# A change to a kernel

A Trainium2 kernel in raw Bass. Each change is traced through the code before it is run; then its result is given, and at the end why.

## The inputs

From the reference program:

~~~python
kernel_name = 'mk_hybrid_d1_jaxref_r8_5ee010'
~~~

The reference program's inputs, by name, type and shape:

~~~text
L0_attn_a_tokens: float32 [8, 256, 128]
L0_attn_a_Wq: float32 [128, 256]
L0_attn_a_Wkv: float32 [128, 1280]
L0_attn_a_Wout: float32 [1024, 128]
L0_attn_b_W: float32 [32, 128]
L0_attn_b_b: float32 [32]
L0_ffn_gate_w: float32 [32, 128]
L0_ffn_expert_gate: float32 [32, 64, 128]
L0_ffn_expert_up: float32 [32, 64, 128]
L0_ffn_expert_down: float32 [32, 128, 64]
L0_ffn_shared_gate_w: float32 [64, 128]
L0_ffn_shared_up_w: float32 [64, 128]
L0_ffn_shared_down_w: float32 [128, 64]
~~~

## The kernel

This version passes the check below. Parts that the changes do not touch are left out, as marked.

~~~python
from contextlib import ExitStack
import numpy as np
import concourse.bass as bass
from concourse import mybir
F32 = mybir.dt.float32
F32R = mybir.dt.float32r
I32 = mybir.dt.int32
ALU = mybir.AluOpType
ACT = mybir.ActivationFunctionType
AX = mybir.AxisListType
P = 128
B, L, D = 8, 256, 128
T = B * L
NT = T // P
H, DK, DV = 16, 16, 64
SLOT = 32
HG = P // SLOT
NG = H // HG
NS = B * NG
E, I, TOPK, NGRP, TOPG = 32, 64, 8, 8, 4
# ... lines 21 to 33 left out
QK = H * DK
WQ_G, WK_G, W_QK, W_V = 0, NG * P, 2 * NG * P, 2 * NG * P + 2 * QK
WA = W_V + H * DV
WG0, WU0, WD0, WS0 = 0, NE * P, 2 * NE * P, 3 * NE * P
WF = WS0 + P
WSD = WF
PIECES = 32
# ... lines 41 to 57 left out
def attention_turns(turns):
    order = [("xT", 0)]
    def coming(n, *names):
# ... lines 61 to 82 stand in the diff
def expert_turns(turns):
    for u in range(NU + 1):
        if u + 1 < NU:
            turns.add(MB, "px", u + 1)
            turns.add(MB, "pl", u + 1)
# ... lines 88 to 99 left out
    at, last = {}, {}
# ... lines 101 to 106 left out
def after(engine, semaphore, count):
    if count <= 0:
        return
    engine.wait_ge(semaphore, count)
def hybrid_layer(nc, x_in, wa_in, wo_in, wb_in, bb_in, gw_in, wf_in, sd_in, band, wdram, out):
# ... lines 112 to 115 left out
    with ExitStack() as ctx:
        def sb(name, shape, dt=F32):
            return ctx.enter_context(nc.sbuf_tensor(name, shape, dt))
# ... lines 119 to 131 left out
        wfl = sb("wfl", [P, WF + P], F32R)
# ... lines 133 to 143 left out
        xnp = sb("xnp", [P, CT, P])
# ... lines 145 to 162 left out
        PS = ctx.enter_context(nc.psum_tensor("PS", [P, 8, 512], F32))
        Z = Sems(ctx, nc, "full0 full5 full6 full7 free0 free5 free6 free7")
        ld = Sems(ctx, nc, "in_x0 in_x in_wv in_wq in_wo in_wf0 in_wf1 in_sd in_gw in_wb in_bb zeroed")
        cs = Sems(ctx, nc, "id0 id half rid rbit low ind0 ind rm rf sel fpad zero sel1 sdz wah wal wfh wfl sdh sdl shz")
        A = Sems(ctx, nc, "stats mv ve rstd xn xTh vraw sqv n2v n2q nm rr vi vc vp qkh S relu a av Oc sqO "
                          "sr n th nmx rec f1 ff fhi f")
        F = Sems(ctx, nc, "p_stats p_mv p_ve p_nm p_rstd p_sh p_xn p_x32 p_xl p_th p_sc p_gs p_g8 p_gr p_gm p_gsel p_ms p_m8 p_mr "
                          "p_ws p_wsel p_winv p_comb wput bc0 bc1 bc2 bc3 G U silu t h hh hl dn oT")
        M = Sems(ctx, nc, "m_stats m_mv m_ve m_nm m_rstd m_sh m_xn m_mx m_ls m_e m_es m_er m_w m_put m_get m_bs2")
        fin_out = ctx.enter_context(nc.semaphore("out_written"))
        def full(*job):
            bank, k = turns.at[job]
            return Z(f"full{bank}"), k
        def freed(*job):
            bank, k = turns.at[job]
            return Z(f"free{bank}"), k
        def bank_of(*job):
            return turns.at[job][0]
        def free_of(*job):
            return Z(f"free{turns.at[job][0]}")
        with ExitStack() as att:
            def ab(name, shape, dt=F32):
# ... lines 185 to 193 stand in the diff
            qkh = ab("qkh", [P, NG, 2 * L], F32R)
            ql = ab("ql", [P, NG, L], F32R)
            kst = ab("kst", [P, NG, L], F32R)
            rl = ab("rl", [P, 2, 2, 2 * L])
            aT = ab("aT", [P, 2, HG, 2 * L])
            Osb = ab("Osb", [P, 2, NG, 2 * L])
            sqO = ab("sqO", [P, NG, 2 * L])
            OTs = ab("OTs", [P, NG, 2 * L])
            n2T = ab("n2T", [P, L])
            n2 = ab("n2", [P, 3, 2, 3 * H])
            nm = ab("nm", [P, 3, 2, 3 * H])
            rr = ab("rr", [P, 3, 2, 2 * H])
            vi = ab("vi", [P, 2, H])
            vc = ab("vc", [P, 2, H])
            n2o = ab("n2o", [P, 2, H])
            sr = ab("sr", [P, 2, H])
            nn = ab("nn", [P, 2, H])
            nmx = ab("nmx", [P, 2, H])
            rec = ab("rec", [P, 2, H])
            f1 = ab("f1", [P, 2, H])
# ... lines 214 to 224 stand in the diff
                return rest.enter_context(nc.sbuf_tensor(name, shape, dt))
            wbc0 = rb("wbc0", [P, NE, CH])
            sil = rb("sil", [P, 2, CH])
# ... lines 228 to 261 left out
            return X[:, tile * D:(tile + n) * D]
        def pair(u, p):
            return u * NP + p
# ... lines 265 to 272 stand in the diff
            sp.dma_start(wb[:, :], wb_in).then_inc(ld("in_wb"), 16)
            sp.dma_start(bb[:, :], bb_in.partition_broadcast(P)).then_inc(ld("in_bb"), 16)
            sp.dma_start(sdr[:, :], sd_in).then_inc(ld("in_sd"), 16)
            def weight_piece(k):
                after(sp, cs("wfl"), k - 1)
                sp.dma_start(wfs[:, k % 2, :], wf_in[:, k * PC:(k + 1) * PC]).then_inc(ld(f"in_wf{k % 2}"), 16)
            weight_piece(0)
            weight_piece(1)
            sp.wait_ge(cs("zero"), 1)
            for t in range(NT):
                sp.dma_start(band_rows[:, t, :], zero[:, :]).then_inc(ld("zeroed"), 16)
            for k in range(2, PIECES):
                weight_piece(k)
            def spread_weights(u):
                sp.wait_ge(*freed("pc", u))
                for k in range(4):
                    after(sp, F(f"bc{k}"), 32 * (u - 1))
                sp.dma_start(wdram[u % 2, :, :], wTs[:, :]).then_inc(F("wput"), 16)
# ... lines 291 to 297 stand in the diff
                for k in range(4):
                    for m in range(2):
                        sp.dma_start(wbc[u % 2][m * I:(m + 1) * I, 4 * k:4 * k + 4, :],
                                     rows[m, 4 * k:4 * k + 4, :].partition_broadcast(I)).then_inc(F(f"bc{k}"), 16)
            def store(c):
                sp.wait_ge(*freed("fo", NC + c))
                sp.dma_start(out_tiles[:, c * CT:(c + 1) * CT, :],
# ... lines 305 to 312 left out
            sp.wait_ge(fin_out, 16 * NC)
        @block.gpsimd
        def _(pool):
# ... lines 316 to 348 left out
            def output_norms(q):
# ... lines 350 to 354 left out
                g.tensor_tensor(nn[:, :, :], sr[:, :, :], rr[:, q % 3, :, 0:H], ALU.mult).then_inc(A("n"), 1)
# ... lines 356 to 365 left out
            def prep_low(u):
                pool.wait_ge(*freed("px", u))
                g.tensor_tensor(fxl[u % 2][:, :], x32[:, :], fxh[u % 2][:, :].bitcast(F32), ALU.subtract).then_inc(F("p_xl"), 1)
# ... lines 369 to 372 left out
            for b in range(B):
                if b + 2 < B:
                    inverse_deviation(b + 2)
                if b:
                    output_norms(b - 1)
                if b + 1 < B:
# ... lines 379 to 386 stand in the diff
                after(pool, M("m_xn"), CT * c)
                g.tensor_scalar(mve[:, :], mmv[:, :, 1], LN_EPS, None, ALU.add).then_inc(M("m_ve"), 1)
                g.tensor_scalar(mnmean[:, :], mmv[:, :, 0], -1.0, None, ALU.mult).then_inc(M("m_nm"), 1)
# ... lines 390 to 394 left out
            def hidden_low(u, p):
                n = pair(u, p)
                pool.wait_ge(F("hh"), n + 1)
                if p < NE:
                    after(pool, F("dn"), n - RING + 1)
                    g.tensor_tensor(hl[:, n % RING, :], hb[:, n % RING, :], hh[:, n % RING, :].bitcast(F32),
                                    ALU.subtract).then_inc(F("hl"), 1)
                else:
                    after(pool, F("dn"), pair(u - 1, NE) + 1)
                    g.tensor_tensor(hls[0:I, :], hb[0:I, n % RING, :], hhs[0:I, :].bitcast(F32),
                                    ALU.subtract).then_inc(F("hl"), 1)
# ... lines 406 to 415 left out
                        mix_deviation(u - 1)
                    if p == 13 and u + 2 < NU:
                        prep_deviation(u + 2)
# ... lines 419 to 431 stand in the diff
                s.activation(v[:, n % 2, t, k * 512:(k + 1) * 512], PS[:, bank_of("v", n, t, k), :],
                             ACT.Copy).then_inc(free_of("v", n, t, k), 1)
            def square_values(n, t):
                act.wait_ge(*freed("v", n, t, 0))
                act.wait_ge(*freed("v", n, t, 1))
                after(act, A("n2v"), 2 * n + t)
# ... lines 438 to 445 stand in the diff
                s.activation(qkh[:, g, :], PS[:, bank_of("g", n, g), :], ACT.Copy).then_inc(A("qkh"), 1)
            def relu(i):
                if i >= NS:
                    return
                for f in range(2):
                    act.wait_ge(A("S"), 2 * i + f + 1)
                    after(act, A("a"), 2 * (i - 1) + f + 1)
                    s.activation(rl[:, f, :, :], PS[:, S0 + 2 * f:S0 + 2 * f + 2, :], ACT.Relu).then_inc(A("relu"), 1)
            def keep_output(i):
                b, g = divmod(i, NG)
                act.wait_ge(A("av"), i + 1)
                if b >= 2:
                    act.wait_ge(*freed("F", b - 2, g))
                s.activation(Osb[:, b % 2, g, :], PS[:, O0, :], ACT.Copy).then_inc(A("Oc"), 1)
                if b >= 1:
                    act.wait_ge(*full("nb", b - 1))
                s.activation(sqO[:, g, :], PS[:, O0, :], ACT.Square).then_inc(A("sqO"), 1)
            def keep_norms(q):
                act.wait_ge(*full("nb", q))
                if q:
                    act.wait_ge(*full("nt", q - 1))
                s.activation(n2T[:, :], PS[:, bank_of("nb", q), 0:L], ACT.Copy).then_inc(free_of("nb", q), 1)
            def keep_factors(q):
                act.wait_ge(*full("ft", q))
                if q:
                    act.wait_ge(*full("F", q - 1, NG - 1))
                s.activation(FT[:, :], PS[:, bank_of("ft", q), 0:L], ACT.Copy).then_inc(free_of("ft", q), 1)
            def tanh_norms(q):
                act.wait_ge(A("n"), q + 1)
                s.activation(th[:, :, :], nn[:, :, :], ACT.Tanh).then_inc(A("th"), 1)
            def weight_high(k):
                act.wait_ge(ld(f"in_wf{k % 2}"), 16 * (k // 2 + 1))
# ... lines 478 to 484 stand in the diff
            def prep_tokens(u):
                act.wait_ge(*full("px", u))
                after(act, F("p_xl"), u)
                if u:
                    act.wait_ge(*full("pl", u - 1))
                s.activation(x32[:, :], PS[:, bank_of("px", u), :], ACT.Copy).then_inc(F("p_x32"), 1)
                s.activation(fxh[u % 2][:, :], PS[:, bank_of("px", u), :], ACT.Copy).then_inc(free_of("px", u), 1)
            def prep_scores(u):
                act.wait_ge(*full("pl", u))
                s.activation(th0[:, :], PS[:, bank_of("pl", u), 0:CT * E], ACT.Tanh, scale=0.5).then_inc(free_of("pl", u), 1)
                act.wait_ge(*freed("pl", u))
                after(act, F("p_ms"), u)
                s.activation(sc[:, :], th0[:, :], ACT.Copy, bias=0.5, scale=0.5).then_inc(F("p_sc"), 1)
            def prep_weights(u):
                act.wait_ge(*full("pc", u))
# ... lines 500 to 521 stand in the diff
                keep_output(NG * b)
                if more:
                    keep_values(n, 0, 0)
# ... lines 525 to 527 left out
                weight_high(NG * b)
                relu(NG * b + 2)
                if more:
# ... lines 531 to 569 stand in the diff
                rows = P if p < NE else I
                after(act, F("h"), n - 1)
                s.activation(sil[0:rows, n % 2, :], PS[0:rows, G0 + n % 2, :], ACT.Silu).then_inc(F("silu"), 1)
            def hidden_high(u, p):
                n = pair(u, p)
                act.wait_ge(F("h"), n + 1)
                if p < NE:
                    after(act, F("dn"), n - RING + 1)
                    s.activation(hh[:, n % RING, :], hb[:, n % RING, :], ACT.Copy).then_inc(F("hh"), 1)
                else:
                    after(act, F("dn"), pair(u - 1, NE) + 1)
                    s.activation(hhs[0:I, :], hb[0:I, n % RING, :], ACT.Copy).then_inc(F("hh"), 1)
            def keep_sum(u):
                act.wait_ge(F("dn"), pair(u, NE) + 1)
                if u:
                    act.wait_ge(*full("fo", u - 1))
                s.activation(oT[:, :], PS[:, D0, :], ACT.Copy).then_inc(F("oT"), 1)
            def mix_normalise(c):
                act.wait_ge(M("m_sh"), c + 1)
                if c >= 2:
                    act.wait_ge(*full("mo", c - 2))
# ... lines 591 to 593 left out
            def mix_put(c):
                act.wait_ge(M("m_w"), c + 1)
                act.wait_ge(ld("zeroed"), 16 * NT)
# ... lines 597 to 663 left out
        def _(dve):
            v_ = nc.vector
            dve.wait_ge(cs("rid"), 1)
            v_.tensor_scalar(rowbit[:, :], rowid[:, :], DK, None, ALU.bitwise_and).then_inc(cs("rbit"), 1)
            dve.wait_ge(cs("rbit"), 1)
            v_.tensor_scalar(lowrows[:, :], rowbit[:, :], -1.0 / DK, None, ALU.mult).then_inc(cs("low"), 1)
# ... lines 670 to 676 left out
            def token_stats(r):
                if r == 1:
                    dve.wait_ge(ld("in_x"), 16)
# ... lines 680 to 685 left out
            def normalise(r):
                dve.wait_ge(A("rstd"), r + 1)
                if r:
                    dve.wait_ge(*full("xT", r - 1))
                for t in range(2):
                    v_.tensor_scalar(xnA[:, t, :], Xt(2 * r + t), mvA[:, t, 0:1], rsA[:, t:t + 1],
# ... lines 692 to 698 stand in the diff
                v_.tensor_reduce(n2[:, n % 3, t, 2 * H:3 * H], sqv[:, :].rearrange("p (h d) -> p h d", d=DV),
# ... lines 700 to 706 stand in the diff
                dve.wait_ge(A("n2q"), 2 * n + t + 1)
                v_.tensor_scalar(nm[:, n % 3, t, :], n2[:, n % 3, t, :], NORM_EPS * NORM_EPS, None, ALU.max).then_inc(A("nm"), 1)
                dve.wait_ge(A("nm"), 2 * n + t + 1)
                v_.reciprocal(rr[:, n % 3, t, :], nm[:, n % 3, t, 0:2 * H]).then_inc(A("rr"), 1)
            def group_low(n, g):
                bank = bank_of("g", n, g)
                dve.wait_ge(A("qkh"), NG * n + g + 1)
                v_.tensor_tensor(ql[:, g, :], PS[:, bank, 0:L], qkh[:, g, 0:L].bitcast(F32), ALU.subtract)
                v_.scalar_tensor_tensor(kst[:, g, :], qkh[:, g, L:2 * L].bitcast(F32), lowrows[:, 0:1],
                                        PS[:, bank, L:2 * L], ALU.mult, ALU.add).then_inc(free_of("g", n, g), 1)
            def squares(i):
                if i >= NS:
                    return
                for f in range(2):
                    dve.wait_ge(A("relu"), 2 * i + f + 1)
                    after(dve, A("av"), i - 1)
                    v_.scalar_tensor_tensor(aT[:, i % 2, 2 * f:2 * f + 2, :], PS[:, S0 + 2 * f:S0 + 2 * f + 2, :], 0.0,
                                            rl[:, f, :, :], ALU.max, ALU.mult).then_inc(A("a"), 1)
            def gather_norms(q):
                dve.wait_ge(*full("nt", q))
                after(dve, A("sr"), q)
                n2i = PS[:, bank_of("nt", q), 0:2 * P].rearrange("p (i c x) -> p i c x", i=2, c=NG)
                v_.tensor_copy(n2o[:, :, :].rearrange("p i (c x) -> p i c x", c=NG), n2i[:, :, :, 0:HG]).then_inc(
                    free_of("nt", q), 1)
            def output_factors(q):
# ... lines 732 to 745 left out
                high, low = slots[:, :, :, 0:HG], slots[:, :, :, HG:2 * HG]
# ... lines 747 to 749 left out
            def scale_output(q, g):
                dve.wait_ge(*full("F", q, g))
                if q:
                    dve.wait_ge(*full("y", q - 1, 1))
                dve.wait_ge(A("Oc"), NG * q + g + 1)
                v_.tensor_tensor(OTs[:, g, :], Osb[:, q % 2, g, :], PS[:, bank_of("F", q, g), :],
                                 ALU.mult).then_inc(free_of("F", q, g), 1)
            def add_attention(q, it):
                dve.wait_ge(*full("y", q, it))
                v_.tensor_tensor(Xt(2 * q + it), Xt(2 * q + it), PS[:, bank_of("y", q, it), 0:P], ALU.add).then_inc(
                    free_of("y", q, it), 1)
            def weight_low(k):
                dve.wait_ge(cs("wfh"), k + 1)
                v_.tensor_tensor(wfl[:, k * PC:(k + 1) * PC], wfs[:, k % 2, :], wfh[:, k * PC:(k + 1) * PC].bitcast(F32),
                                 ALU.subtract).then_inc(cs("wfl"), 1)
            def prep_stats(u):
# ... lines 766 to 775 left out
            def group_scores(u):
                dve.wait_ge(F("p_sc"), u + 1)
                v_.tensor_reduce(gs[:, :, 0:NGRP], sc[:, :].rearrange("p (t g e) -> p t g e", t=CT, e=EPG), AX.X,
                                 ALU.add).then_inc(F("p_gs"), 1)
                dve.wait_ge(F("p_gs"), u + 1)
                for t in range(CT):
                    v_.max(g8[:, t, :], gs[:, t, 0:NGRP]).then_inc(F("p_g8"), 1)
            def choose_groups(u):
                dve.wait_ge(F("p_g8"), CT * (u + 1))
                v_.tensor_copy(gr[:, :, 0:TOPG], g8[:, :, 0:TOPG]).then_inc(F("p_gr"), 1)
                dve.wait_ge(F("p_gr"), u + 1)
                for t in range(CT):
                    v_.match_replace(gm[:, t, :], gr[:, t, :], gs[:, t, :], -1.0).then_inc(F("p_gm"), 1)
            def mask_scores(u):
# ... lines 790 to 799 left out
            def choose_experts(u):
                dve.wait_ge(F("p_m8"), CT * (u + 1))
                for t in range(CT):
                    v_.match_replace(mr[:, t, :], m8[:, t, :], ms[:, t, :], 0.0).then_inc(F("p_mr"), 1)
                v_.tensor_reduce(ws[:, :], m8[:, :, :], AX.X, ALU.add).then_inc(F("p_ws"), 1)
            def combine(u):
                dve.wait_ge(F("p_mr"), CT * (u + 1))
                v_.tensor_tensor(wsel[:, :, :], ms[:, :, :], mr[:, :, :], ALU.subtract).then_inc(F("p_wsel"), 1)
# ... lines 808 to 811 left out
                if u:
                    dve.wait_ge(*full("pc", u - 1))
# ... lines 814 to 819 left out
            v_.memset(wfh[I:P, WSD:WSD + P].bitcast(F32), 0.0).then_inc(cs("sdz"), 1)
            v_.memset(wfl[I:P, WSD:WSD + P].bitcast(F32), 0.0).then_inc(cs("sdz"), 1)
            dve.wait_ge(ld("in_x0"), 16)
# ... lines 823 to 902 stand in the diff
                if p < NE:
                    bank = up_bank[u, p][0]
# ... lines 905 to 908 left out
                    after(dve, F("hl"), n - RING + 1)
# ... lines 910 to 914 left out
            def add_experts(u):
                c = u % NC
                dve.wait_ge(*full("fo", u))
                v_.tensor_tensor(Xt(c * CT, CT), Xt(c * CT, CT), PS[:, bank_of("fo", u), :], ALU.add).then_inc(
                    free_of("fo", u), 1)
            def mix_stats(c):
                dve.wait_ge(*freed("fo", c))
# ... lines 922 to 927 left out
            def mix_logits(c):
# ... lines 929 to 935 left out
                v_.tensor_tensor(ls[:, :, :], lb[:, :, :], mx[:, :].unsqueeze(2).to_broadcast([P, CT, K]),
                                 ALU.subtract).then_inc(M("m_ls"), 1)
# ... lines 938 to 946 left out
            def mix_halo(c):
                dve.wait_ge(*full("mu", c))
                if c:
                    dve.wait_ge(*full("mo", c - 1))
                v_.tensor_copy(bs2[:, :, :], PS[0:K, bank_of("mu", c), 0:CT // 2 * P].rearrange("p (t l) -> p t l", l=P)).then_inc(
                    free_of("mu", c), 1)
            def add_mix(c):
                dve.wait_ge(*full("mo", c))
                v_.tensor_tensor(Xt(c * CT, CT), Xt(c * CT, CT), PS[:, bank_of("mo", c), :], ALU.add).then_inc(
                    free_of("mo", c), 1)
            for u in range(NU):
                first = u == 0
                for p in range(NP):
                    hidden(u, p)
                    if first:
                        if p == 0:
# ... lines 963 to 969 stand in the diff
                        if p == 8:
                            scale_output(B - 1, 0)
                            scale_output(B - 1, 1)
# ... lines 973 to 979 stand in the diff
                    if 2 <= u < NC + 2:
                        if p == 0:
# ... lines 982 to 1007 left out
        def _(pe):
            def mm(o, w, m, start, stop):
                return nc.tensor.matmul(o, w, m, start=start, stop=stop)
            def split3(o, wh_, wl_, mh_, ml_, start=True, stop=True):
                mm(o, wh_, mh_, start, False)
                mm(o, wh_, ml_, False, False)
                return mm(o, wl_, mh_, False, stop)
            filled = {MB: 0, W2: 0, W0: 0, W1: 0}
            def turn(*job):
# ... lines 1017 to 1019 left out
                after(pe, Z(f"free{bank}"), k - 1)
                return bank, Z(f"full{bank}")
            def transpose_tokens(n):
                pe.wait_ge(A("xn"), 2 * (n + 1))
                bank, done = turn("xT", n)
                for t in range(2):
                    last = nc.tensor.transpose(PS[:, bank, t * P:(t + 1) * P], xnA[:, t, :], ident[:, :])
# ... lines 1027 to 1033 stand in the diff
            def pairs(n, t):
                bank, done = turn("qk", n, t)
                by_token(n, t, W_QK, bank).then_inc(done, 1)
            def group(n, g):
                bank, done = turn("g", n, g)
# ... lines 1039 to 1045 stand in the diff
                    return
                b, g = divmod(i, NG)
                pe.wait_ge(*freed("g", b, g))
                after(pe, A("a"), 2 * i)
# ... lines 1050 to 1078 left out
            def transpose_norms(q):
                pe.wait_ge(*freed("nb", q))
                bank, done = turn("nt", q)
                for it in range(2):
                    last = nc.tensor.transpose(PS[:, bank, it * P:(it + 1) * P], n2T[:, it * P:(it + 1) * P], ident[:, :])
                last.then_inc(done, 1)
# ... lines 1085 to 1090 left out
            def spread_factors(q, g):
                pe.wait_ge(*freed("ft", q))
                bank, done = turn("F", q, g)
                rows = slice(SLOT * g, SLOT * (g + 1))
                for s in range(2):
                    last = mm(PS[:, bank, s * L:(s + 1) * L], sel[rows, s, :], FT[rows, :], True, True)
                last.then_inc(done, 1)
            def project(q, it):
                for g in range(NG):
                    pe.wait_ge(*freed("F", q, g))
                bank, done = turn("y", q, it)
                nk = H * DV // P
                for k in range(nk):
                    last = mm(PS[:, bank, 0:P], OTs[:, k // 2, (k % 2) * L + it * P:(k % 2) * L + (it + 1) * P], wout[:, k, :],
                              k == 0, k == nk - 1)
                last.then_inc(done, 1)
            def prep_transpose(u):
                pe.wait_ge(F("p_xn"), CT * (u + 1))
                bank, done = turn("px", u)
                for t in range(CT):
                    last = nc.tensor.transpose(PS[:, bank, t * P:(t + 1) * P], xnp[:, t, :], ident[:, :])
                last.then_inc(done, 1)
            def prep_logits(u):
                pe.wait_ge(F("p_x32"), u + 1)
                bank, done = turn("pl", u)
                for t in range(CT):
                    last = mm(PS[:, bank, t * E:(t + 1) * E], x32[:, t * P:(t + 1) * P], gw[:, :], True, True)
                last.then_inc(done, 1)
            def prep_combine(u):
                pe.wait_ge(F("p_comb"), u + 1)
                bank, done = turn("pc", u)
                for t in range(CT):
                    last = nc.tensor.transpose(PS[0:E, bank, t * P:(t + 1) * P], comb[:, t, :], ident[:, :])
# ... lines 1124 to 1140 stand in the diff
            pe.wait_ge(ld("in_gw"), 16)
            for b in range(B):
# ... lines 1143 to 1148 stand in the diff
                    pairs(n, 1)
                attend(NG * b)
                if more:
                    values(n, 0, 0)
                    values(n, 0, 1)
# ... lines 1154 to 1191 stand in the diff
                after(pe, F("silu"), n - 1)
                if n >= 2 and (n - 2) % NP == NE:
                    pe.wait_ge(F("h"), n - 1)
                if p == NE:
                    cols = slice(WS0, WS0 + P)
                    split3(PS[:, G0 + n % 2, :], wfh[:, cols], wfl[:, cols], xh_, xl_).then_inc(F("G"), 1)
                    return
                cols = slice(WG0 + p * P, WG0 + (p + 1) * P)
                split3(PS[:, G0 + n % 2, :], wfh[:, cols], wfl[:, cols], xh_, xl_).then_inc(F("G"), 1)
# ... lines 1201 to 1203 left out
                if u == 0 and p == 1:
                    pe.wait_ge(A("sqO"), NS)
                if bank == W0 and used is None:
                    pe.wait_ge(Z(f"free{W0}"), turns.count[W0])
                cols = slice(WU0 + p * P, WU0 + (p + 1) * P)
                split3(PS[:, bank, :], wfh[:, cols], wfl[:, cols], xh_, xl_).then_inc(F("U"), 1)
            def down(u, p):
# ... lines 1211 to 1216 left out
                if p < NE:
                    cols = slice(WD0 + p * P, WD0 + (p + 1) * P)
                    split3(PS[:, D0, :], wfh[:, cols], wfl[:, cols], hh[:, n % RING, :], hl[:, n % RING, :],
                           start=p == 0, stop=False).then_inc(F("dn"), 1)
                else:
                    cols = slice(WSD, WSD + P)
# ... lines 1223 to 1253 left out
            def mix_apply(c):
                pe.wait_ge(*freed("mb", c))
                pe.wait_ge(*freed("mu", c))
# ... lines 1257 to 1263 left out
            pe.wait_ge(A("a"), 2 * NS)
            pe.wait_ge(cs("wfl"), PIECES)
            pe.wait_ge(cs("sdl"), 1)
            pe.wait_ge(cs("sdz"), 2)
            pe.wait_ge(ld("in_wb"), 16)
            for u in range(NU):
                pe.wait_ge(F("p_xl"), u + 1)
                first = u == 0
                for p in range(NP):
# ... lines 1273 to 1276 left out
                        pe.wait_ge(cs("shz"), 2)
                    gate_up(u, p)
                    if p == LAG:
# ... lines 1280 to 1290 stand in the diff
                        if p == 8:
                            spread_factors(B - 1, 0)
                            spread_factors(B - 1, 1)
                        if p == 9:
                            spread_factors(B - 1, 2)
                            spread_factors(B - 1, 3)
                        if p in (10, 11):
                            project(B - 1, p - 10)
# ... lines 1299 to 1322 left out
def layout(L0_attn_a_tokens, L0_attn_a_Wq, L0_attn_a_Wkv, L0_attn_a_Wout, L0_attn_b_W, L0_attn_b_b, L0_ffn_gate_w,
# ... lines 1324 to 1332 left out
    wa = np.concatenate([q_twice, k_twice, wq, wk.reshape(D, H * DK), wv.reshape(D, H * DV)], axis=1)
# ... lines 1334 to 1361 left out
~~~

## The check

Each version is built for the chip and then run in the instruction-level simulator with its race detector on. The run must end, and the outputs must be finite and agree with the reference within bounds. A version can fail by a data race, a semaphore race, a deadlock, NaN or inf, wrong values, a read of memory that it has not written, or a refusal by the build. The simulator fills memory that was never written with NaN and refuses most reads of bytes that still belong to an earlier tile.

## Change 1, to the kernel above

~~~diff
--- before.py
+++ after.py
@@ -61,22 +61,21 @@
         return list(names) if n < B else []
     def late(q, *names):
         return list(names) if q >= 0 else []
-    order += [("qk", 0, 0), ("qk", 0, 1), ("v", 0, 0, 0), ("v", 0, 0, 1), ("v", 0, 1, 0), ("v", 0, 1, 1)]
-    order += [("g", 0, g) for g in range(NG)] + [("xT", 1)]
+    order += [("g", 0, g) for g in range(NG)] + [("xT", 1), ("qk", 0, 0), ("qk", 0, 1)]
+    order += [("v", 0, 0, 0), ("v", 0, 0, 1), ("v", 0, 1, 0), ("v", 0, 1, 1)]
     for b in range(B):
         n, q, r = b + 1, b - 1, b - 2
-        last = b == B - 1
+        order += late(r, ("F", r, 2), ("F", r, 3)) + ([("pl", 0)] if b == B - 1 else [])
         order += coming(n, ("qk", n, 0), ("qk", n, 1), ("v", n, 0, 0), ("v", n, 0, 1)) + late(q, ("nb", q))
-        order += coming(n, ("v", n, 1, 0), ("v", n, 1, 1)) + late(q, ("nt", q)) + late(r, ("y", r, 0))
-        order += [("px", 0)] if last else []
-        order += coming(n, ("g", n, 0), ("g", n, 1), ("g", n, 2), ("g", n, 3)) + late(r, ("y", r, 1))
-        order += [("pl", 0)] if last else []
-        order += coming(n + 1, ("xT", n + 1)) + late(q, ("ft", q), ("F", q, 0), ("F", q, 1), ("F", q, 2), ("F", q, 3))
-        order += [("pc", 0)] if last else []
+        order += late(q, ("nt", q)) + coming(n, ("v", n, 1, 0), ("v", n, 1, 1)) + late(r, ("y", r, 0))
+        order += coming(n, ("g", n, 0), ("g", n, 1)) + ([("pc", 0)] if b == B - 1 else [])
+        order += coming(n, ("g", n, 2), ("g", n, 3)) + ([("px", 0)] if b == B - 2 else [])
+        order += coming(n + 1, ("xT", n + 1)) + late(q, ("ft", q)) + late(r, ("y", r, 1))
+        order += late(q, ("F", q, 0), ("F", q, 1))
     for k, job in enumerate(order):
         turns.add((W0, W1, W2)[k % 3], *job)
     r, q = B - 2, B - 1
-    order = [("y", r, 0), ("nb", q), ("nt", q), ("y", r, 1), ("ft", q)]
+    order = [("F", r, 2), ("F", r, 3), ("nb", q), ("y", r, 0), ("nt", q), ("y", r, 1), ("ft", q)]
     order += [("F", q, g) for g in range(NG)] + [("y", q, 0), ("y", q, 1)]
     for k, job in enumerate(order):
         turns.add((W0, W1)[k % 2], *job)
@@ -185,9 +184,9 @@
                 return att.enter_context(nc.sbuf_tensor(name, shape, dt))
             wah = ab("wah", [P, WA], F32R)
             wal = ab("wal", [P, WA], F32R)
-            xTh = ab("xTh", [P, 2, L], F32R)
-            xTl = ab("xTl", [P, 2, L], F32R)
-            sqqk = ab("sqqk", [P, 2 * QK])
+            xTh = ab("xTh", [P, L], F32R)
+            xTl = ab("xTl", [P, L], F32R)
+            sqqk = ab("sqqk", [P, 2, 2 * QK])
             sqv = ab("sqv", [P, H * DV])
             wfs = ab("wfs", [P, 2, PC])
             v = ab("v", [P, 2, 2, H * DV])
@@ -214,11 +213,11 @@
             th = ab("th", [P, 2, H])
             ff = ab("ff", [P, 2, H])
             FT = ab("FT", [P, L], F32R)
+            xnA = ab("xnA", [P, 2, P])
             stA = ab("stA", [P, 2, 6])
             mvA = ab("mvA", [P, 2, 2])
             veA = ab("veA", [P, 2])
             rsA = ab("rsA", [P, 2])
-        xnA = xnp[:, 0:2, :]
         wa = Osb[:, :, :, :].rearrange("p a g l -> p (a g l)")[:, 0:WA]
         with ExitStack() as rest:
             def rb(name, shape, dt=F32):
@@ -265,8 +264,8 @@
         @block.sync
         def _(sp):
             sp.dma_start(X[:, 0:2 * D].rearrange("p (t d) -> p t d", d=D), x_tiles[:, 0:2, :]).then_inc(ld("in_x0"), 16)
-            sp.dma_start(wa[:, W_V:WA], wa_in[:, W_V:WA]).then_inc(ld("in_wv"), 16)
-            sp.dma_start(wa[:, 0:W_V], wa_in[:, 0:W_V]).then_inc(ld("in_wq"), 16)
+            sp.dma_start(wa[:, 0:W_QK], wa_in[:, 0:W_QK]).then_inc(ld("in_wq"), 16)
+            sp.dma_start(wa[:, W_QK:WA], wa_in[:, W_QK:WA]).then_inc(ld("in_wv"), 16)
             sp.dma_start(X[:, 2 * D:NT * D].rearrange("p (t d) -> p t d", d=D), x_tiles[:, 2:NT, :]).then_inc(ld("in_x"), 16)
             sp.dma_start(wout[:, :, :], wo_in.rearrange("(k p) d -> p k d", p=P)).then_inc(ld("in_wo"), 16)
             sp.dma_start(gw[:, :], gw_in).then_inc(ld("in_gw"), 16)
@@ -291,7 +290,8 @@
                 sp.wait_ge(F("wput"), 16 * (u + 1))
                 after(sp, F("h"), pair(u - 1, 0))
                 if u == 0:
-                    sp.wait_ge(cs("wfl"), PIECES)
+                    sp.wait_ge(*full("g", B - 1, NG - 1))
+                    sp.wait_ge(A("n2v"), 2 * B)
                 if u == 1:
                     sp.wait_ge(*freed("y", B - 1, 1))
                 rows = wdram[u % 2, :, :].rearrange("(s m) t -> m s t", m=2)
@@ -379,8 +379,9 @@
                     for t in range(2):
                         value_scales(b + 1, t)
                         scale_values(b + 1, t)
-                else:
+                if b == B - 3:
                     prep_deviation(0)
+                if b == B - 2:
                     prep_low(0)
             def mix_deviation(c):
                 pool.wait_ge(M("m_mv"), CT * (c + 1))
@@ -419,13 +420,13 @@
         @block.scalar
         def _(act):
             s = nc.scalar
-            act.wait_ge(ld("in_wv"), 16)
-            s.activation(wah[:, W_V:WA], wa[:, W_V:WA], ACT.Copy).then_inc(cs("wah"), 1)
+            act.wait_ge(ld("in_wq"), 16)
+            s.activation(wah[:, 0:W_QK], wa[:, 0:W_QK], ACT.Copy).then_inc(cs("wah"), 1)
             def tokens_high(n):
                 act.wait_ge(*full("xT", n))
-                if n >= 2:
-                    act.wait_ge(*full("g", n - 2, NG - 1))
-                s.activation(xTh[:, n % 2, :], PS[:, bank_of("xT", n), 0:L], ACT.Copy).then_inc(A("xTh"), 1)
+                if n >= 1:
+                    act.wait_ge(*full("g", n - 1, NG - 1))
+                s.activation(xTh[:, :], PS[:, bank_of("xT", n), 0:L], ACT.Copy).then_inc(A("xTh"), 1)
             def keep_values(n, t, k):
                 act.wait_ge(*full("v", n, t, k))
                 after(act, A("av"), NG * (n - 1))
@@ -438,8 +439,8 @@
                 s.activation(sqv[:, :], v[:, n % 2, t, :], ACT.Square).then_inc(A("sqv"), 1)
             def square_pairs(n, t):
                 act.wait_ge(*full("qk", n, t))
-                after(act, A("n2q"), 2 * n + t)
-                s.activation(sqqk[:, :], PS[:, bank_of("qk", n, t), :], ACT.Square).then_inc(free_of("qk", n, t), 1)
+                after(act, A("n2q"), 2 * (n - 1) + t + 1)
+                s.activation(sqqk[:, t, :], PS[:, bank_of("qk", n, t), :], ACT.Square).then_inc(free_of("qk", n, t), 1)
             def group_high(n, g):
                 act.wait_ge(*full("g", n, g))
                 after(act, A("S"), 2 * (NG * (n - 1) + g + 1))
@@ -478,7 +479,8 @@
                 s.activation(wfh[:, k * PC:(k + 1) * PC], wfs[:, k % 2, :], ACT.Copy).then_inc(cs("wfh"), 1)
             def prep_normalise(u):
                 act.wait_ge(F("p_sh"), u + 1)
-                act.wait_ge(*(full("px", u - 1) if u else full("xT", B - 1)))
+                if u:
+                    act.wait_ge(*full("px", u - 1))
                 for t in range(CT):
                     s.activation(xnp[:, t, :], Xt((u % NC) * CT + t), ACT.Identity, bias=shift[:, t:t + 1],
                                  scale=rstd[:, t:t + 1]).then_inc(F("p_xn"), 1)
@@ -500,22 +502,26 @@
                 after(act, F("wput"), 16 * u)
                 s.activation(wTs[:, :], PS[0:E, bank_of("pc", u), :], ACT.Copy).then_inc(free_of("pc", u), 1)
             tokens_high(0)
-            act.wait_ge(ld("in_wq"), 16)
-            s.activation(wah[:, 0:W_V], wa[:, 0:W_V], ACT.Copy).then_inc(cs("wah"), 1)
+            group_high(0, 0)
+            group_high(0, 1)
+            act.wait_ge(ld("in_wv"), 16)
+            s.activation(wah[:, W_QK:WA], wa[:, W_QK:WA], ACT.Copy).then_inc(cs("wah"), 1)
+            group_high(0, 2)
+            group_high(0, 3)
+            relu(0)
+            tokens_high(1)
             square_pairs(0, 0)
             square_pairs(0, 1)
             for t in range(2):
                 keep_values(0, t, 0)
                 keep_values(0, t, 1)
                 square_values(0, t)
-            for g in range(NG):
-                group_high(0, g)
-            tokens_high(1)
-            relu(0)
             for b in range(B):
                 n, q = b + 1, b - 1
                 more, last = n < B, b == B - 1
                 relu(NG * b + 1)
+                if last:
+                    prep_scores(0)
                 if more:
                     square_pairs(n, 0)
                     square_pairs(n, 1)
@@ -531,39 +537,37 @@
                     square_values(n, 0)
                     keep_values(n, 1, 0)
                     keep_values(n, 1, 1)
-                if last:
-                    prep_normalise(0)
                 keep_output(NG * b + 1)
                 if more:
                     square_values(n, 1)
                 weight_high(NG * b + 1)
+                if b == B - 2:
+                    prep_normalise(0)
+                relu(NG * b + 3)
+                if more:
+                    group_high(n, 0)
+                    group_high(n, 1)
                 if last:
-                    prep_tokens(0)
-                relu(NG * b + 3)
+                    prep_weights(0)
+                keep_output(NG * b + 2)
+                if more:
+                    group_high(n, 2)
+                    group_high(n, 3)
                 if b:
                     tanh_norms(q)
-                if more:
-                    group_high(n, 0)
-                    group_high(n, 1)
-                keep_output(NG * b + 2)
-                if more:
-                    group_high(n, 2)
-                    group_high(n, 3)
                 weight_high(NG * b + 2)
-                if last:
-                    prep_scores(0)
                 relu(NG * b + 4)
                 if n + 1 < B:
                     tokens_high(n + 1)
+                keep_output(NG * b + 3)
                 if b:
                     keep_factors(q)
-                keep_output(NG * b + 3)
                 weight_high(NG * b + 3)
                 if b == 0:
                     act.wait_ge(ld("in_sd"), 16)
                     s.activation(wfh[0:I, WSD:WSD + P], sdr[:, :], ACT.Copy).then_inc(cs("sdh"), 1)
-                if last:
-                    prep_weights(0)
+                if b == B - 2:
+                    prep_tokens(0)
             def gate(u, p):
                 n = pair(u, p)
                 act.wait_ge(F("G"), n + 1)
@@ -692,7 +696,7 @@
                                      ALU.subtract, ALU.mult).then_inc(A("xn"), 1)
             def tokens_low(n):
                 dve.wait_ge(A("xTh"), n + 1)
-                v_.tensor_tensor(xTl[:, n % 2, :], PS[:, bank_of("xT", n), 0:L], xTh[:, n % 2, :].bitcast(F32),
+                v_.tensor_tensor(xTl[:, :], PS[:, bank_of("xT", n), 0:L], xTh[:, :].bitcast(F32),
                                  ALU.subtract).then_inc(free_of("xT", n), 1)
             def value_norms(n, t):
                 dve.wait_ge(A("sqv"), 2 * n + t + 1)
@@ -700,7 +704,7 @@
                                  AX.X, ALU.add).then_inc(A("n2v"), 1)
             def pair_norms(n, t):
                 dve.wait_ge(*freed("qk", n, t))
-                v_.tensor_reduce(n2[:, n % 3, t, 0:2 * H], sqqk[:, :].rearrange("p (h d) -> p h d", d=DK),
+                v_.tensor_reduce(n2[:, n % 3, t, 0:2 * H], sqqk[:, t, :].rearrange("p (h d) -> p h d", d=DK),
                                  AX.X, ALU.add).then_inc(A("n2q"), 1)
             def clear_norms(n, t):
                 dve.wait_ge(A("n2v"), 2 * n + t + 1)
@@ -823,80 +827,86 @@
             token_stats(0)
             normalise(0)
             dve.wait_ge(cs("wah"), 1)
-            v_.tensor_tensor(wal[:, W_V:WA], wa[:, W_V:WA], wah[:, W_V:WA].bitcast(F32), ALU.subtract).then_inc(cs("wal"), 1)
+            v_.tensor_tensor(wal[:, 0:W_QK], wa[:, 0:W_QK], wah[:, 0:W_QK].bitcast(F32), ALU.subtract).then_inc(cs("wal"), 1)
             tokens_low(0)
+            dve.wait_ge(cs("low"), 1)
+            group_low(0, 0)
+            group_low(0, 1)
             dve.wait_ge(cs("wah"), 2)
-            v_.tensor_tensor(wal[:, 0:W_V], wa[:, 0:W_V], wah[:, 0:W_V].bitcast(F32), ALU.subtract).then_inc(cs("wal"), 1)
-            dve.wait_ge(cs("low"), 1)
+            v_.tensor_tensor(wal[:, W_QK:WA], wa[:, W_QK:WA], wah[:, W_QK:WA].bitcast(F32), ALU.subtract).then_inc(cs("wal"), 1)
+            group_low(0, 2)
+            group_low(0, 3)
             token_stats(1)
+            squares(0)
+            normalise(1)
             pair_norms(0, 0)
             pair_norms(0, 1)
+            tokens_low(1)
             for t in range(2):
                 value_norms(0, t)
                 clear_norms(0, t)
-            normalise(1)
-            for g in range(NG):
-                group_low(0, g)
-            tokens_low(1)
-            squares(0)
             dve.wait_ge(cs("sel1"), 2)
             dve.wait_ge(cs("fpad"), 1)
             for b in range(B):
                 n, q, r = b + 1, b - 1, b - 2
                 more, last = n < B, b == B - 1
+                if r >= 0:
+                    scale_output(r, 2)
+                    scale_output(r, 3)
                 if n + 1 < B:
                     token_stats(n + 1)
-                if last:
-                    prep_stats(0)
+                if b:
+                    weight_low(NG * b - 1)
                 squares(NG * b + 1)
                 if more:
                     pair_norms(n, 0)
                     pair_norms(n, 1)
-                weight_low(NG * b)
                 if n + 1 < B:
                     normalise(n + 1)
+                if last:
+                    group_scores(0)
+                    choose_groups(0)
+                if b:
+                    gather_norms(q)
+                weight_low(NG * b)
+                squares(NG * b + 2)
                 if more:
                     value_norms(n, 0)
                     clear_norms(n, 0)
-                squares(NG * b + 2)
-                if b:
-                    gather_norms(q)
-                weight_low(NG * b + 1)
+                if b == B - 3:
+                    prep_stats(0)
+                if last:
+                    mask_scores(0)
+                    choose_experts(0)
+                    combine(0)
                 if more:
                     value_norms(n, 1)
                     clear_norms(n, 1)
+                weight_low(NG * b + 1)
                 squares(NG * b + 3)
                 if r >= 0:
                     add_attention(r, 0)
                 if more:
                     group_low(n, 0)
                     group_low(n, 1)
-                weight_low(NG * b + 2)
+                    group_low(n, 2)
+                    group_low(n, 3)
                 if b:
                     output_factors(q)
-                if more:
-                    group_low(n, 2)
-                    group_low(n, 3)
-                if last:
-                    group_scores(0)
-                    choose_groups(0)
-                    mask_scores(0)
+                weight_low(NG * b + 2)
                 squares(NG * b + 4)
-                if r >= 0:
-                    add_attention(r, 1)
                 if n + 1 < B:
                     tokens_low(n + 1)
-                if last:
-                    choose_experts(0)
-                    combine(0)
-                weight_low(NG * b + 3)
                 if b == 0:
                     dve.wait_ge(cs("sdh"), 1)
                     v_.tensor_tensor(wfl[0:I, WSD:WSD + P], sdr[:, :], wfh[0:I, WSD:WSD + P].bitcast(F32),
                                      ALU.subtract).then_inc(cs("sdl"), 1)
+                if r >= 0:
+                    add_attention(r, 1)
                 if b:
-                    for g in range(NG):
-                        scale_output(q, g)
+                    scale_output(q, 0)
+                    scale_output(q, 1)
+            weight_low(NS - 1)
             def hidden(u, p):
                 n = pair(u, p)
                 dve.wait_ge(F("silu"), n + 1)
@@ -963,7 +973,7 @@
                             v_.memset(hhs[I:P, :].bitcast(F32), 0.0).then_inc(cs("shz"), 1)
                             v_.memset(hls[I:P, :].bitcast(F32), 0.0).then_inc(cs("shz"), 1)
                             prep_stats(1)
-                        if p == 1:
+                        if p == 2:
                             gather_norms(B - 1)
                         if p == 5:
                             output_factors(B - 1)
@@ -973,7 +983,10 @@
                         if p == 9:
                             scale_output(B - 1, 2)
                             scale_output(B - 1, 3)
-                        if p in (0, 2):
+                        if p == 0:
+                            scale_output(B - 2, 2)
+                            scale_output(B - 2, 3)
+                        if p in (1, 3):
                             add_attention(B - 2, p // 2)
                         if p in (10, 11):
                             add_attention(B - 1, p - 10)
@@ -1027,7 +1040,7 @@
                 last.then_inc(done, 1)
             def by_token(n, t, w0, bank):
                 cols = slice(t * P, (t + 1) * P)
-                return split3(PS[:, bank, :], xTh[:, n % 2, cols], xTl[:, n % 2, cols], wah[:, w0:w0 + 512], wal[:, w0:w0 + 512])
+                return split3(PS[:, bank, :], xTh[:, cols], xTl[:, cols], wah[:, w0:w0 + 512], wal[:, w0:w0 + 512])
             def values(n, t, k):
                 bank, done = turn("v", n, t, k)
                 by_token(n, t, W_V + 512 * k, bank).then_inc(done, 1)
@@ -1039,7 +1052,7 @@
                 for part, w0 in enumerate((WQ_G, WK_G)):
                     cols = slice(w0 + g * P, w0 + (g + 1) * P)
                     last = split3(PS[:, bank, part * L:(part + 1) * L], wah[:, cols], wal[:, cols],
-                                  xTh[:, n % 2, :], xTl[:, n % 2, :])
+                                  xTh[:, :], xTl[:, :])
                 last.then_inc(done, 1)
             def score(i):
                 if i >= NS:
@@ -1124,17 +1137,18 @@
                 last.then_inc(done, 1)
             pe.wait_ge(cs("id"), 1)
             transpose_tokens(0)
+            pe.wait_ge(cs("wal"), 1)
+            pe.wait_ge(*freed("xT", 0))
+            for g in range(NG):
+                group(0, g)
+            score(0)
+            transpose_tokens(1)
             pe.wait_ge(cs("wal"), 2)
-            pe.wait_ge(*freed("xT", 0))
             pairs(0, 0)
             pairs(0, 1)
             for t in range(2):
                 values(0, t, 0)
                 values(0, t, 1)
-            for g in range(NG):
-                group(0, g)
-            transpose_tokens(1)
-            score(0)
             pe.wait_ge(cs("ind"), 4)
             pe.wait_ge(cs("sel"), 4)
             pe.wait_ge(ld("in_wo"), 16)
@@ -1143,6 +1157,11 @@
                 n, q, r = b + 1, b - 1, b - 2
                 more, last_batch = n < B, b == B - 1
                 score(NG * b + 1)
+                if r >= 0:
+                    spread_factors(r, 2)
+                    spread_factors(r, 3)
+                if last_batch:
+                    prep_logits(0)
                 if more:
                     pe.wait_ge(*freed("xT", n))
                     pairs(n, 0)
@@ -1154,38 +1173,37 @@
                 if b:
                     norms(q)
                 score(NG * b + 2)
+                if b:
+                    transpose_norms(q)
                 if more:
                     values(n, 1, 0)
                     values(n, 1, 1)
                 attend(NG * b + 1)
-                if b:
-                    transpose_norms(q)
                 if r >= 0:
                     project(r, 0)
-                if last_batch:
-                    prep_transpose(0)
                 score(NG * b + 3)
                 if more:
                     group(n, 0)
                     group(n, 1)
+                if last_batch:
+                    prep_combine(0)
                 attend(NG * b + 2)
                 if more:
                     group(n, 2)
                     group(n, 3)
-                if r >= 0:
-                    project(r, 1)
-                if last_batch:
-                    prep_logits(0)
+                if b == B - 2:
+                    prep_transpose(0)
                 score(NG * b + 4)
                 if n + 1 < B:
                     transpose_tokens(n + 1)
                 attend(NG * b + 3)
                 if b:
                     transpose_factors(q)
-                    for g in range(NG):
-                        spread_factors(q, g)
-                if last_batch:
-                    prep_combine(0)
+                if r >= 0:
+                    project(r, 1)
+                if b:
+                    spread_factors(q, 0)
+                    spread_factors(q, 1)
             def gate_up(u, p):
                 n = pair(u, p)
                 xh_, xl_ = fxh[u % 2][:, :], fxl[u % 2][:, :]
@@ -1280,11 +1298,14 @@
                         down(u, 0)
                     if first:
                         if p == 0:
-                            project(B - 2, 0)
+                            spread_factors(B - 2, 2)
+                            spread_factors(B - 2, 3)
                             norms(B - 1)
                         if p == 1:
+                            project(B - 2, 0)
+                        if p == 2:
                             transpose_norms(B - 1)
-                        if p == 2:
+                        if p == 3:
                             project(B - 2, 1)
                         if p == 6:
                             transpose_factors(B - 1)
~~~

### Trace

**Step 1. The hunks, in order.**
- `attention_turns`: new bank order over W0, W1, W2. `g(0,*)` and `xT 1` now come before `qk(0,*)` and `v(0,*,*)`. `F(r,2..3)` moves a batch later, and the `pl/pc/px` turns move.
- Buffers: `xTh` and `xTl` go from `[P, 2, L]` to `[P, L]`. `sqqk` goes from `[P, 2*QK]` to `[P, 2, 2*QK]`.
- `xnA` becomes its own tensor instead of a view of `xnp`.
- Sync queue: `wa` is loaded as `0:W_QK` (`in_wq`), then `W_QK:WA` (`in_wv`). The first weight spread waits on `g(B-1,3)` and `n2v` instead of `wfl`.
- Pool: `prep_deviation(0)` moves to batch B-3, `prep_low(0)` to B-2.
- ACT: `tokens_high` waits on `g(n-1,3)`; `square_pairs` writes `sqqk[:, t]`; the first `prep_normalise` drops its wait on `xT`; the start and loop are reordered.
- DVE: `tokens_low`, `pair_norms` and `wal` take the new shapes; the start and loop are reordered; `scale_output(r, 2..3)` and `weight_low` come later.
- PE: `by_token` and `group` read single `xTh`/`xTl`; the start and loop are reordered; expert-phase turns shift.

**Step 2. Turn order against PE calls.** Start: `xT 0` W0, `g00` W1, `g01` W2, `g02` W0, `g03` W1, `xT 1` W2, `qk00` W0, `qk01` W1, `v000` W2. PE calls `transpose_tokens(0)`, four `group`, `transpose_tokens(1)`, two `pairs`, then `values`. These agree. In the loop the order is F(r,2), F(r,3), pl, qk, v, nb, nt, v, y(r,0), g, g, pc, g, g, px, xT, ft, y(r,1), F, F. The PE body issues the same sequence, including `pl` after `F(r,2..3)` in the last batch. The expert list `F, F, nb, y, nt, y, ft` fits p = 0, 0, 0, 1, 2, 3, 6.

**Step 3. Does the start run forward, or does it stick?** `g02` needs W0 freed by `tokens_low(0)`, which DVE issues after the first `wal`. `g03` needs `group_low(0,0)`, and `xT 1` needs `group_low(0,1)`; both stand ahead of DVE's `dve.wait_ge(cs("wah"), 2)`. ACT issues `group_high(0,0)` and `(0,1)` before its second `wah` copy. `score(0)` precedes `transpose_tokens(1)`, so `relu(0)`, `squares(0)` and then `normalise(1)` can proceed. `normalise(1)` also waits for `rstd`, whose producer is among the lines left out. On the printed lines there is no cycle up to `transpose_tokens(1)`.

**Step 4. Single `xTh`: who still reads batch 0 when batch 1 is written?** The writer on ACT is `tokens_high(1)`:
`act.wait_ge(*full("xT", n))`, `if n >= 1: act.wait_ge(*full("g", n - 1, NG - 1))`, then `s.activation(xTh[:, :], ...)`.
With n = 1 the waits are `full xT 1` and `full g(0,3)`.

The PE readers of batch 0, in issue order, are `group(0,0..3)`, and then, after `score(0)` and `transpose_tokens(1)`, `pairs(0,0)`, `pairs(0,1)` and four `values(0,t,k)`. The pairs and values go through `by_token`, which reads `xTh[:, cols]` and `xTl[:, cols]`.

The wait on `g(0,3)` covers the four groups. It does not cover the pairs or values, which PE issues later. `full xT 1` also comes from an instruction ahead of them. Both waits can therefore be met before `pairs(0,0)` has read anything.

**Step 5. Could another wait hold that write back?** ACT order is `group_high(0,2)`, `group_high(0,3)`, `relu(0)`, `tokens_high(1)`, `square_pairs(0,0)`. The first wait on a `qk` completion stands behind `tokens_high(1)`. None of the earlier ACT waits depends on `pairs` or `values`.

On the other side, PE goes from `transpose_tokens(1)` to `pe.wait_ge(cs("wal"), 2)` and `pairs(0,0)`. `wal` 2 comes from the DVE subtract of `W_QK:WA`, which is issued before `group_low(0,2)`. That gives no order against `xTh` of batch 1. `turn("qk",0,0)` waits for W0, freed by `group_low(0,2)`, which is also early. So nothing puts the ACT write before or after the PE reads. The Trainium skill's overview says engines run in parallel and synchronise only through semaphores, and no semaphore links these two. The suspicion stands: write and reads of the same SBUF bytes are unordered.

The timing also favours an actual overlap. PE issues `pairs(0,0)` right behind the transpose, whose completion releases the ACT write, and six three-pass products of batch 0 are still queued.

**Step 6. The same for `xTl`.** `tokens_low(1)` on DVE comes after `pair_norms(0,0)` and `pair_norms(0,1)`, which wait for `freed qk`. The pairs are therefore done before it. The values of batch 0 follow the pairs on PE. `tokens_low(1)` waits only for `A("xTh") >= 2` besides, so `values(0,...)` read `xTl` unordered against it: a second instance.

**Step 7. Steady state.** For n = 1, PE issues pairs, values, then `group(1,0..3)`, and `tokens_high(2)` waits on `g(1,3)`. Since matmuls complete in program order, as the Trainium skill's TensorE page states, that count covers every earlier read. The loop is sound; only the prologue, where the groups were moved to the front, breaks the premise.

**Step 8. `sqqk` and `xnA`.** `square_pairs(n,t)` waits `n2q >= 2(n-1)+t+1`, the `pair_norms(n-1,t)` that read half t. For n = 0 the count is at most 0 and nothing is needed. `xnA` is now separate, so dropping the `xT` wait in `prep_normalise(0)` loses nothing. Space changes by +2 KiB for `sqqk`, −2 KiB for the pair `xTh`/`xTl` and +1 KiB for `xnA`; the total cannot be formed from the printed lines.

**Step 9. Weight pieces.** `weight_low(4b+3)` slips into the next batch. `weight_high(4b+4)` needs piece 4b+4, whose load waits `wfl >= 4b+3`, that is, `weight_low(4b+2)`, issued in batch b. No cycle appears. The final `weight_low(NS - 1)` supplies the last count.

**Step 10. `wa` under `Osb`.** `keep_output(0)` overwrites `wa` only after `av`, which needs `squares(0)`; DVE issues that after both `wal` subtracts, and ACT has made both copies earlier. With same-engine order and the chained waits this looks covered.

**Step 11. Weighing.** The prologue conflict on `xTh` lies on every schedule and is met early, before the loop. A wrong result would follow if the write lands first, but the unordered access itself should be reported first. The forecast is a data race between ACT's `tokens_high(1)` and PE's `pairs(0,*)`/`values(0,*)`.

Verdict before the run: it fails with a data race (chance of passing: 4 in 100).

### Result

The version failed with a data race.

~~~text
RaceCondition: Single-core race (core 0)
WRITE(xTh) without proper synchronization with prior op READ(xTh) which is PE instruction #46, but this WRITE is only synchronized with PE instructions through #44.
Prior Instruction I-5265 :  PE Matmult out=[dt.float32@PS_set+3072:[[4096, 128], [1, 512]]] in=[dt.float32r@wal_set+1024:[[2560, 128], [1, 512]], dt.float32r@xTh_set:[[256, 128], [1, 128]]] start_tensor_calc=False stop_tensor_calc=False tile_size=(128, 128) tile_position=(0, 0) 
Current Instruction I-1037 : ACT Activation wait:S[full7]>=2 out=[dt.float32r@xTh_set:[[256, 128], [1, 256]]] in=[dt.float32@PS_set+2560:[[4096, 128], [1, 256]], 0, 1, 0] func=ActivationFunctionType.Copy  update:S[xTh]++1
~~~

## Trying a fix

Steps 4 and 6 found it: PE #46 is the second product of `pairs(0, 0)`, while `full7` >= 2 covers only #44, the transpose. `xT 1` must follow the values in turns and queues. Likewise `wbc0` likely overlaps `wfs`, so the first spread again needs `wfl` at `PIECES`.

~~~diff
--- before.py
+++ after.py
@@ -62,6 +62,6 @@
     def late(q, *names):
         return list(names) if q >= 0 else []
-    order += [("g", 0, g) for g in range(NG)] + [("xT", 1), ("qk", 0, 0), ("qk", 0, 1)]
-    order += [("v", 0, 0, 0), ("v", 0, 0, 1), ("v", 0, 1, 0), ("v", 0, 1, 1)]
+    order += [("g", 0, g) for g in range(NG)] + [("qk", 0, 0), ("qk", 0, 1)]
+    order += [("v", 0, 0, 0), ("v", 0, 0, 1), ("v", 0, 1, 0), ("v", 0, 1, 1), ("xT", 1)]
     for b in range(B):
         n, q, r = b + 1, b - 1, b - 2
@@ -293,4 +293,5 @@
                     sp.wait_ge(*full("g", B - 1, NG - 1))
                     sp.wait_ge(A("n2v"), 2 * B)
+                    sp.wait_ge(cs("wfl"), PIECES)
                 if u == 1:
                     sp.wait_ge(*freed("y", B - 1, 1))
@@ -510,5 +511,4 @@
             group_high(0, 3)
             relu(0)
-            tokens_high(1)
             square_pairs(0, 0)
             square_pairs(0, 1)
@@ -517,4 +517,5 @@
                 keep_values(0, t, 1)
                 square_values(0, t)
+            tokens_high(1)
             for b in range(B):
                 n, q = b + 1, b - 1
@@ -842,8 +843,8 @@
             pair_norms(0, 0)
             pair_norms(0, 1)
-            tokens_low(1)
             for t in range(2):
                 value_norms(0, t)
                 clear_norms(0, t)
+            tokens_low(1)
             dve.wait_ge(cs("sel1"), 2)
             dve.wait_ge(cs("fpad"), 1)
@@ -1143,5 +1144,4 @@
                 group(0, g)
             score(0)
-            transpose_tokens(1)
             pe.wait_ge(cs("wal"), 2)
             pairs(0, 0)
@@ -1150,4 +1150,5 @@
                 values(0, t, 0)
                 values(0, t, 1)
+            transpose_tokens(1)
             pe.wait_ge(cs("ind"), 4)
             pe.wait_ge(cs("sel"), 4)
~~~

The completion of `xT 1` now follows every batch 0 read of `xTh` and `xTl`. It takes W2 after `v(0, 0, 1)`, which `keep_values` frees, so no cycle shows. The bytes before `wfs` sum to 30720 against 32768 for `wbc0`, if `NE` is 16 and `CH` 512; the `wfl` wait covers that overlap. The turn count is unchanged. Another hidden fault in the expert phase, where memory is reused at offsets not printed, is the chief risk. Chance of passing: 77 in 100.

The patched version passed the check.

The pass bears out moving `xT 1`: its completion follows every batch-0 read. It cures the fault in the simulator, with no chip run, and gives up the place of `xT 1` ahead of the pairs and values. Corrections: `full7` >= 2 counts `g(0,3)`; the transpose's count is `full5` at 2. Step 6's values were ordered after `tokens_low(1)`. The `wfl` hunk, a guess at left-out lines, was not tested alone.

## Why change 1 failed

`xTh` lost its `n % 2` slot, so `tokens_high(1)` writes the bytes from which batch 0 is read. In the passing kernel `transpose_tokens(1)` also stood behind every batch 0 read on PE. The start was turned round, so neither of that write's two waits, `full("xT", 1)` and `full("g", 0, 3)`, was for an instruction behind the pairs.

The deciding rule comes from the message: the write must be synchronized with the prior reads through the last one. Since PE completes matmuls in order (the Trainium skill's TensorE page), a wait covers only reads issued up to the one it names.

The values of batch 0 had a second fault. In the failing version `values(0, 0, 0)` takes W2 after `xT 1`, so it waits for `tokens_low(1)` and reads batch 1's tokens. A chip would be harmed by that order as well as by the race (from the code, not run). The same move of `xT 1` mends both.

The trace in hindsight. Step 4 decided it: the `g(0,3)` wait does not cover later pairs.

Step 5, "nothing puts the ACT write before or after the PE reads", is false for the values. W2 goes `g01`, `xT 1`, `v000`, so `v000` needs `free5` at 2, given by `tokens_low(1)`, which needs `xTh` at 2.

Step 6, "`values(0,...)` read `xTl` unordered against it", is false for the same reason: they are ordered after it and read the wrong batch. Step 11 repeats it with "`values(0,*)`". The patched version has neither hazard.

Step 3 left the `rstd` producer open. The dropped `cs("wfl")` wait in `spread_weights` was not traced. The first result settles only the pairs race; the pass settles neither the values' wrong batch, which no message named, nor whether the `wfl` wait is needed.

To carry over. When a double-buffered operand becomes single and the prologue is reordered, check that the overwriting write waits for the last reader in issue order there, or for something ordered behind that reader, and trace bank turns to see whether later readers are forced behind the overwrite.
